# A change to a kernel

A Trainium2 kernel in raw Bass for eight cores. Each change is traced through the code before it is run; then its result is given, and at the end why.

## The inputs

From the reference program:

~~~python
kernel_name = 'mk_seq_preln_d1_jaxref_2048_0d474c'
def setup_inputs(seed: int = 0):
    np.random.seed(seed)
    _w = jnp.asarray
    def _L0_attn_setup():
        import jax, jax.numpy as jnp
        import numpy as np
        HID = 2048
        EXPAND = 2
        INTER = EXPAND * HID
        NH = 64
        HD = 64
        NG = 8
        SS = 128
        CK = 4
        CH = 256
        EPS = 1e-06
        CONV_DIM = INTER + 2 * NG * SS
        PROJ = INTER + CONV_DIM + NH
        B_SZ, SEQ = (2, 2048)
        def segment_sum(x):
            T = x.shape[-1]
            x = jnp.repeat(x[..., None], T, axis=-1)
            x = jnp.where(jnp.tril(jnp.ones((T, T), dtype=bool), k=-1), x, 0.0)
            s = jnp.cumsum(x, axis=-2)
            return jnp.where(jnp.tril(jnp.ones((T, T), dtype=bool), k=0), s, -jnp.inf)
        key = jax.random.key(seed)
        ks = jax.random.split(key, 6)
        sc = 0.02
        return {'input_states': jax.random.normal(ks[0], (B_SZ, SEQ, HID), dtype=jnp.float32), 'in_proj_w': jax.random.normal(ks[1], (HID, PROJ), dtype=jnp.float32) * sc, 'conv_w': jax.random.normal(ks[2], (CK, 1, CONV_DIM), dtype=jnp.float32) * sc, 'conv_b': jnp.zeros((CONV_DIM,), dtype=jnp.float32), 'dt_bias': jnp.ones((NH,), dtype=jnp.float32), 'A_log': jnp.log(jnp.arange(1, NH + 1, dtype=jnp.float32)), 'D': jnp.ones((NH,), dtype=jnp.float32), 'norm_w': jnp.ones((INTER,), dtype=jnp.float32), 'out_proj_w': jax.random.normal(ks[3], (INTER, HID), dtype=jnp.float32) * sc}
    _L0_attn_in = _L0_attn_setup()
    def _L0_ffn_setup():
        import jax, jax.numpy as jnp
        import numpy as np
        D_MODEL = 2048
        D_EXPERT = 8192
        EPS = 1e-08
        def ternary_quant(w):
            scale = jnp.mean(jnp.abs(w)) + EPS
            q = jnp.clip(jnp.round(w / scale), -1.0, 1.0) * scale
            return w + jax.lax.stop_gradient(q - w)
        key = jax.random.key(seed)
        k_x, k_up, k_gate, k_down = jax.random.split(key, 4)
        std_in = 1.0 / np.sqrt(D_MODEL)
        std_exp = 1.0 / np.sqrt(D_EXPERT)
        return {'x': jax.random.normal(k_x, (4, 2048, D_MODEL), dtype=jnp.float32), 'W_up': jax.random.normal(k_up, (D_EXPERT, D_MODEL), dtype=jnp.float32) * std_in, 'W_gate': jax.random.normal(k_gate, (D_EXPERT, D_MODEL), dtype=jnp.float32) * std_in, 'W_down': jax.random.normal(k_down, (D_MODEL, D_EXPERT), dtype=jnp.float32) * std_exp}
    _L0_ffn_in = _L0_ffn_setup()
    _d = {
        "L0_attn_input_states": _L0_attn_in["input_states"],
        "L0_attn_in_proj_w": _L0_attn_in["in_proj_w"],
        "L0_attn_conv_w": _L0_attn_in["conv_w"],
        "L0_attn_conv_b": _L0_attn_in["conv_b"],
        "L0_attn_dt_bias": _L0_attn_in["dt_bias"],
        "L0_attn_A_log": _L0_attn_in["A_log"],
        "L0_attn_D": _L0_attn_in["D"],
        "L0_attn_norm_w": _L0_attn_in["norm_w"],
        "L0_attn_out_proj_w": _L0_attn_in["out_proj_w"],
        "L0_ffn_W_up": _L0_ffn_in["W_up"],
        "L0_ffn_W_gate": _L0_ffn_in["W_gate"],
        "L0_ffn_W_down": _L0_ffn_in["W_down"],
    }
    _x0 = _d["L0_attn_input_states"]
    _d["L0_attn_input_states"] = jax.random.normal(jax.random.fold_in(jax.random.key(seed), 1), (8, 2048, 2048), dtype=_x0.dtype)
    del _x0
    return _d
~~~

## The kernel

This version passes the check below. Parts that the changes do not touch are left out, as marked.

~~~python
import numpy as np
import ml_dtypes
import concourse.bass as bass
import concourse.mybir as mybir
from contextlib import ExitStack
from concourse.bass_utils import run_bass_kernel_spmd
F32 = mybir.dt.float32
BF16 = mybir.dt.bfloat16
AF = mybir.ActivationFunctionType
ALU = mybir.AluOpType
AX = mybir.AxisListType
T = 2048
DM = 2048
INTER = 4096
NH, HDIM, NG, SSZ = 64, 64, 8, 128
CONV_DIM = 6144
PROJ = 10304
DE = 8192
EPS_LN = 1e-5
EPS_RMS = 1e-6
EPS_Q = 1e-8
NSLAB = 48
NW = 11
def make_consts():
    c = {}
    c["ident_b"] = np.eye(128, dtype=ml_dtypes.bfloat16)
    c["cums_pos"] = np.triu(np.ones((128, 128), np.float32))
    c["ones_f"] = np.ones((128, 128), np.float32)
    c["rev_strict"] = np.tril(np.ones((128, 128), np.float32), -1)
    c["mask_neg"] = (-1e30 * np.tril(np.ones((128, 128)), -1)).astype(ml_dtypes.bfloat16)
    ind = np.zeros((128, 8, 128), np.float32)
    for r in range(24):
        ind[r, r % 8] = 1.0
    c["head_ind"] = ind.reshape(128, 1024).astype(ml_dtypes.bfloat16)
    st = np.zeros((128, 128), np.float32)
    st[24:27] = -1.0
    c["minus_rows"] = st.astype(ml_dtypes.bfloat16)
    return c
class K:
    def __init__(self):
        self.nc = bass.Bass("TRN2", target_bir_lowering=False)
        self.ctx = ExitStack()
    def sb(self, name, cols, dt, rows=128):
        return self.ctx.enter_context(self.nc.sbuf_tensor(name, [rows, cols], dt))
    def sem(self, name):
        return self.ctx.enter_context(self.nc.semaphore(name))
    def vb(self, kb, cols):
        o = int(kb * 512)
        return self.M[:, o:o + cols]
    def vf(self, kb, cols):
        return self.vb(kb, 2 * cols).bitcast(F32)
    def build(self):
        nc = self.nc
        inp = lambda n, s, d=F32: nc.dram_tensor(n, list(s), d, kind="ExternalInput").ap()
        scr = lambda n, s, d: nc.dram_tensor(n, list(s), d, kind="Internal").ap()
# ... lines 56 to 63 left out
        const_in = [
            ("ident_b", 128, BF16, 128, None), ("eps128", 4, F32, 128, None),
            ("ones_f", 128, F32, 128, None),
            ("convw", NSLAB * 4, F32, 128, None), ("convb", NSLAB, F32, 128, None),
            ("mask_neg", 128, BF16, 128, None), ("dtb128", NH, F32, 128, 145.25),
            ("dcol", 32, F32, 128, None), ("nwcol", 32, F32, 128, None),
            ("cums_pos", 128, F32, 128, 144), ("rev_strict", 128, F32, 128, 144.5),
            ("alog128", NH, F32, 128, 145.5),
            ("minus_rows", 128, BF16, 128, 173), ("minus_rows", 128, BF16, 128, 173.25),
            ("head_ind", 1024, BF16, 128, 169), ("head_ind", 1024, BF16, 128, 171)]
        self.consts = []
        c, src = {}, {}
        for n, w, d, r, kb in const_in:
            if kb is None:
                c[n] = self.sb("c_" + n, w, d, r)[:, :]
            else:
                c[n] = self.vb(kb, w) if d == BF16 else self.vf(kb, w)
            if n not in src:
                src[n] = inp(n, (r, w), d)
            self.consts.append((c[n], src[n]))
        self.c = c
        self.out = nc.dram_tensor("out", [T, DM], F32, kind="ExternalOutput").ap()
        self.tern_s = scr("tern_s", (192, 128, 2048), BF16)
        self.wo_b = scr("wo_b", (INTER, DM), BF16)
        self.dec_s = scr("dec_s", (8, 2, 8, 3, 8, 128), BF16)
        self.eac_s = scr("eac_s", (8, 2, 8, 8, 128), BF16)
        self.tab_s = scr("tab_s", (8, 128, 3, 128), F32)
        self.ynT_s = scr("ynT_s", (16, 128, 32, 128), BF16)
        self.x1_s = scr("x1_s", (T, DM), F32)
        self.x2T_s = scr("x2T_s", (128, 8, 16, 128), BF16)
        self.c_expa = self.vf(145.75, NH)
        self.sums = self.sb("abs_sums", 256, F32)
        self.c_scal = self.sb("c_scal", 16, F32)
        self.st2 = self.sb("ln_stats", 80, F32)
        self.t1, self.t2 = self.vf(153, 1024), self.vf(157, 1024)
        self.wdt = self.vb(161, 1024)
        self.r1 = self.vf(165, 1024)
        self.tabs = [self.vf(o, 1024) for o in (196, 200, 161)]
        self.split = [self.vb(o, 1024) for o in (181, 183, 189, 191)]
        self.P = self.ctx.enter_context(nc.psum_tensor("pb", [128, 4096], F32))
        self.pb = [self.P[:, i * 512:(i + 1) * 512] for i in range(8)]
# ... lines 105 to 158 left out
        self.ctx.close()
        return nc
    def join(self, e):
        self.phase += 1
        e.drain().then_inc(self.s_phase, 1)
        e.wait_ge(self.s_phase, 5 * self.phase)
    def declare(self):
        s = self.sem
        self.s_const = s("const_landed")
        self.s_jl = [s("job_landed0"), s("job_landed1")]
        self.s_job = s("job_done")
        self.s_vl = s("vector_job_landed")
        self.s_vjob = s("vector_job_done")
        self.s_wow = [s("wo_written0"), s("wo_written1")]
        self.s_jd = [s(f"down_job_landed{i}") for i in range(4)]
        self.s_djob = s("down_job_done")
        self.s_red = s("sums_reduced")
        self.s_sum = s("sums_broadcast")
        self.s_scl = s("mean_done")
        self.s_scal = s("scales_ready")
        self.s_x = [s(f"x_landed{i}") for i in range(3)]
        self.s_lnst = s("ln1_stat_step")
        self.s_lnrs = s("ln1_rstd_step")
# ... lines 182 to 191 left out
        self.s_tg = [s("group_tables_landed0"), s("group_tables_landed1")]
        self.s_wl = [s(f"w_slab_landed{i}") for i in range(NW)]
        self.s_dn = s("slab_done")
        self.s_rel = s("slab_evicted")
# ... lines 196 to 200 left out
        self.s_dmm = s("decay_exponents_done")
        self.s_sm = [s("decay_rows_landed0"), s("decay_rows_landed1")]
        self.s_eac = [s("eac_landed0"), s("eac_landed1")]
        self.s_trd = s("chunk_evicted")
# ... lines 205 to 246 left out
    def act_consts(self, e):
        for dst, src in self.consts:
            e.dma_start(out=dst, in_=src).then_inc(self.s_const, 16)
        e.wait_ge(self.s_const, 16 * len(self.consts))
        e.activation(self.c_expa[:, :], self.c["alog128"], AF.Exp)
    def wtile(self, t):
        if t >= 128:
            return self.wd_in[t - 128]
        return (self.wg_in if t % 2 else self.wu_in)[t // 2]
    def x_buf(self, tt):
        return self.vf(112 + 8 * (tt % 3), 2048)
    def xl1(self, tt):
        return self.vb(136 + 4 * (tt % 2), 2048)
    def xlnT(self):
        return self.vb(0, 32768).rearrange("p (k c) -> p k c", k=16)
    def ln1_bank(self, tt, half):
        return self.pb[4 + 2 * (tt % 2) + half].bitcast(BF16)
# ... lines 264 to 288 left out
    def dve_ln1_evict(self, e, tt):
        e.wait_ge(self.s_lntr, 2 * tt + 1)
        e.tensor_copy(self.xlnT()[:, 0:8, tt * 128:(tt + 1) * 128],
                      self.ln1_bank(tt, 0).rearrange("p (k c) -> p k c", c=128)
                      ).then_inc(self.s_lnevV, 1)
# ... lines 294 to 319 left out
    def w_slot(self, s):
        return self.vb(64 + 4 * (s % NW), 2048)
    def feat(self, j):
        return self.feats()[:, j, :]
    def feats(self):
        return self.vb(112, 9216).rearrange("p (j c) -> p j c", j=6)
    def gates(self):
        return self.vb(130, 6144).rearrange("p (j c) -> p j c", j=4)
    def xc(self, v):
        o = 142 * 512 + 520 * (v % 6)
        return self.M[:, o:o + 517]
    def acc(self, v):
        return self.vf(148.25 + 2.0625 * (v % 2), 514)
    def at(self, kb, q, cols):
        w = cols * 2 / 1024
        return self.vb(kb + w * (q % 2), cols)
    def Ebuf(self, q):
        return self.at(153, q, 1024)
    def Mbuf(self, q):
        return self.at(157, q, 1024)
    def Chbuf(self, q):
        return self.at(161, q, 1024)
    def eac(self, q):
        return self.at(165, q, 1024)
    def mov(self, q):
        return self.at(169, q, 1024)
    def stat(self, q):
        return self.at(173, q, 128)
    def sc(self, q):
        return self.at(173.5, q, 128)
    def btm(self, q):
        return self.at(174, q, 128)
    def hsdt(self, q):
        return self.at(175, q, 1024)
    def hsdt_heads(self, q):
        return self.hsdt(q).rearrange("p (a x d) -> p a x d", a=4, x=4)[:, :, 0:4:3, :]
    def hsdec(self, q):
        return self.at(179, q, 512)
    def S32(self):
        return self.vf(181, 512)
    def Stmp(self):
        return self.vf(183, 512)
    def Spad(self, q):
        return self.at(185, q, 1024)
    def yf(self, q):
        return self.at(189, q, 512)
    def dhs(self, q):
        return self.at(191, q, 512)
    def hg(self, k, q):
        o = 384 * (q // 16 % 2) + 128 * k + q % 16 * 8
        return self.vf(193, 768)[:, o:o + 8]
    def wait_tables(self, e, q):
        e.wait_ge(self.s_tg[q // 16 % 2], 16 * (q // 32 + 1))
    def by_group(self, t):
        return t.rearrange("p (g c h) -> p c g h", g=8, c=16)
    def slabs_of(self, hf):
        return range(5 * hf, 5 * hf + 5)
    def steps_of(self, m, hf):
        return [q for q in (4 * m - 5 + 2 * hf, 4 * m - 4 + 2 * hf) if 0 <= q < 128]
    def pos(self, q):
        return q * 128 % 1536
    def n_upd(self, q):
        return 15 * (q // 16) + min(q % 16, 14) + 1
    def pe_dt(self, e):
        e.wait_ge(self.s_wdt, 16)
        for tt in range(16):
            for k in range(16):
                mm = e.matmul(self.pb[6 + tt // 8][:, (tt % 8) * 64:(tt % 8 + 1) * 64],
# ... lines 388 to 443 left out
    def sp_dt(self, e):
        for k in range(3):
            if k == 0:
                e.wait_ge(self.s_spt, 1)
            else:
                e.wait_ge(self.s_dtA, 3 + k)
            e.dma_start(out=self.tab_s.transpose([2, 1, 0, 3])[k],
                        in_=self.tabs[k].rearrange("p (g c) -> p g c", g=8)).then_inc(self.s_tab, 16)
        for k in (3, 0, 1, 2):
            if k == 3:
                e.wait_ge(self.s_dtA, 7)
            elif k:
                e.wait_ge(self.s_dtV, 4 + k)
            for cp in range(2):
                for g in range(8):
                    r = cp * 64 + g * 8
                    src = self.split[k][r:r + 8, :].rearrange("h (c l) -> h c l", c=8)
                    dst = self.eac_s[:, cp, g] if k == 3 else self.dec_s[:, cp, g, k]
                    e.dma_start(out=dst.transpose([1, 0, 2]), in_=src).then_inc(self.s_tab, 16)
        e.wait_ge(self.s_tab, 16 * 67)
    def pe_fused(self, e):
        e.wait_ge(self.s_dtA, 7)
        e.wait_ge(self.s_dtV, 4)
        for m in range(34):
            for hf in range(2):
                steps = self.steps_of(m, hf)
                for i, j in enumerate(self.slabs_of(hf)):
                    if m < 32:
                        self.pe_slab(e, m, j)
                    if i < 2:
                        for q in steps:
                            if (q - (4 * m - 5)) % 2 == i:
                                self.pe_x1(e, m, q)
                    for q in steps:
                        if i == 2 + 2 * ((q - (4 * m - 5)) % 2):
                            self.pe_x2(e, q)
    def pe_slab(self, e, m, j):
        n = 10 * m + j
        g, tb = divmod(m, 4)
        s = 10 * g + j
        w = self.w_slot(s)
        if tb == 0:
            e.wait_ge(self.s_wl[s % NW], 16 * (s // NW + 1))
        if n >= 3:
            e.wait_ge(self.s_rel, n - 2)
        for k in range(16):
            mm = e.matmul(self.pb[n % 3], w[:, k * 128:(k + 1) * 128],
                          self.xlnT()[:, k, tb * 512:(tb + 1) * 512],
                          start=(k == 0), stop=(k == 15))
        mm.then_inc(self.s_dn, 1)
    def tr_bank(self):
        return self.pb[3].bitcast(BF16)
    def scores(self):
        return self.pb[3][:, 320:448]
    def pe_x1(self, e, m, q):
        p = self.pos(q)
        e.wait_ge(self.s_sil, 6 * min(m, 32))
        if q:
            e.wait_ge(self.s_trd, 3 * q)
        for j in range(5):
            e.transpose(self.tr_bank()[:, j * 128:(j + 1) * 128], self.feat(j)[:, p:p + 128],
                        self.c["ident_b"])
        e.matmul(self.scores(), self.feat(4)[:, p:p + 128], self.feat(5)[:, p:p + 128],
                 start=True, stop=True).then_inc(self.s_x1, 1)
        e.wait_ge(self.s_sm[q % 2], 32 * (q // 2 + 1))
        if q:
            e.wait_ge(self.s_exp, q)
        for b in range(2):
            e.matmul(self.pb[4 + b].rearrange("p (h l) -> p h l", h=4), self.c["ident_b"],
                     self.c["mask_neg"].unsqueeze(1).broadcast_to([128, 4, 128]),
                     start=True, stop=False)
        for b in range(2):
            mm = e.matmul(self.pb[4 + b], self.stat(q), self.mov(q)[:, b * 512:(b + 1) * 512],
                          start=False, stop=True)
        mm.then_inc(self.s_dmm, 1)
    def pe_x2(self, e, q):
        c = q % 16
        e.wait_ge(self.s_dh, q + 1)
        e.wait_ge(self.s_m, q + 1)
        if q:
            e.wait_ge(self.s_yev, q)
        e.matmul(self.pb[6], self.c["ident_b"],
                 self.dhs(q), start=True, stop=False)
        if c:
            e.wait_ge(self.s_ch, q + 1)
            e.wait_ge(self.s_scast, self.n_upd(q - 1))
        for h in range(8):
            y = self.pb[6][:, (h // 2) * 128:(h // 2 + 1) * 128]
            mm = e.matmul(y, self.hsdt(q)[:, h * 128:(h + 1) * 128],
                          self.Mbuf(q)[:, h * 128:(h + 1) * 128], start=False,
                          stop=(c == 0 and h == 7))
            if c:
                mm = e.matmul(y, self.Spad(q)[:, h * 128:(h + 1) * 128],
                              self.Chbuf(q)[:, h * 128:(h + 1) * 128], start=False,
                              stop=(h == 7))
        mm.then_inc(self.s_y, 1)
        e.wait_ge(self.s_hdec, q + 1)
        if q:
            e.wait_ge(self.s_sadd, self.n_upd(q - 1))
        e.matmul(self.pb[7], self.btm(q), self.hsdec(q), start=True, stop=True
                 ).then_inc(self.s_x2, 1)
    def dve_fused(self, e):
        for i in range(2):
            e.memset(self.hsdt(i), 0.0)
            e.memset(self.Spad(i), 0.0).then_inc(self.s_clr, 1)
        for v in range(6):
            e.memset(self.xc(v), 0.0).then_inc(self.s_clr, 1)
        last = None
        for m in range(34):
            for hf in range(2):
                steps = self.steps_of(m, hf)
                if last is not None:
                    self.dve_y(e, last)
                if m + hf and m <= 32 and 6 * m + 3 * hf <= 192:
                    self.dve_conv(e, 6 * m + 3 * hf - 1)
                if steps:
                    self.dve_tr(e, steps[0])
                if m < 32:
                    self.dve_conv(e, 6 * m + 3 * hf)
                if steps:
                    self.dve_job(e, steps[0])
                for q in steps:
                    if q != steps[0]:
                        self.dve_tr(e, q)
                    self.dve_ch(e, q)
                    self.dve_m(e, q)
                if len(steps) == 2 or (steps and m == 33):
                    self.dve_y(e, steps[0])
                last = steps[1] if len(steps) == 2 else (steps[0] if steps and m < 33 else None)
                if m < 32:
                    self.dve_conv(e, 6 * m + 3 * hf + 1)
                if len(steps) == 2:
                    self.dve_job(e, steps[1])
    def conv_width(self, v):
        tb = v // 6 % 4
        return (2 if tb == 0 else 0), (514 if tb == 3 else 512)
    def cw(self, v, k):
        s = self.conv_slab(v)
        return self.c["convw"][:, s * 4 + k:s * 4 + k + 1]
    def conv_slab(self, v):
        g, j = v // 24, v % 6
        return 4 * g + j if j < 4 else 32 + 8 * (j - 4) + g
    def dve_conv(self, e, v):
        lo, hi = self.conv_width(v)
        x, a = self.xc(v), self.acc(v)
        e.wait_ge(self.s_tap, v + 1)
        for i, k in enumerate((0, 2, 3)):
            if i:
                e.wait_ge(self.s_cv, 4 * v + i)
            e.scalar_tensor_tensor(a[:, lo:hi], x[:, lo + k:hi + k], self.cw(v, k), a[:, lo:hi],
                                   ALU.mult, ALU.add).then_inc(self.s_cv, 1)
        if v // 6 % 4 == 3:
            e.memset(x[:, 0:3], 0.0).then_inc(self.s_cv, 1)
        else:
            e.tensor_copy(x[:, 0:3], x[:, 512:515]).then_inc(self.s_cv, 1)
    def dve_tr(self, e, q):
        e.wait_ge(self.s_x1, q + 1)
        if q >= 2:
            e.wait_ge(self.s_x2, q - 1)
        e.tensor_copy(self.sc(q), self.scores()).then_inc(self.s_trd, 1)
        e.tensor_copy(self.btm(q), self.tr_bank()[:, 512:640]).then_inc(self.s_trd, 1)
        self.wait_tables(e, q)
        e.tensor_tensor(self.hsdt_heads(q),
                        self.tr_bank()[:, 0:512].rearrange("p (a x d) -> p a x d", a=4, x=2),
                        self.hg(0, q).rearrange("p (a x) -> p a x", a=4).unsqueeze(3)
                        .broadcast_to([128, 4, 2, 64]), ALU.mult).then_inc(self.s_trd, 1)
    def dve_ch(self, e, q):
        p = self.pos(q)
        e.wait_ge(self.s_eac[q % 2], 16 * (q // 2 + 1))
        h8 = lambda t: t.rearrange("p (h l) -> p h l", h=8)
        e.tensor_tensor(h8(self.Chbuf(q)), h8(self.eac(q)),
                        self.feat(5)[:, p:p + 128].unsqueeze(1).broadcast_to([128, 8, 128]),
                        ALU.mult).then_inc(self.s_ch, 1)
    def dve_m(self, e, q):
        h8 = lambda t: t.rearrange("p (h l) -> p h l", h=8)
        e.wait_ge(self.s_exp, q + 1)
        e.wait_ge(self.s_trd, 3 * q + 1)
        e.tensor_tensor(h8(self.Mbuf(q)), h8(self.Ebuf(q)),
                        self.sc(q).unsqueeze(1).broadcast_to([128, 8, 128]), ALU.mult
                        ).then_inc(self.s_m, 1)
    def dve_y(self, e, q):
        p, c = self.pos(q), q % 16
        e.wait_ge(self.s_y, q + 1)
        e.wait_ge(self.s_rel, 10 * (q // 4 + 1))
        if q >= 2:
            e.wait_ge(self.s_yw[q % 2], 16 * (q // 2))
        e.tensor_tensor(self.yf(q).rearrange("p (j l) -> p j l", j=4),
                        self.pb[6].rearrange("p (j l) -> p j l", j=4),
                        self.gates()[:, :, p:p + 128], ALU.mult).then_inc(self.s_yev, 1)
        if c == 15:
            return
        e.wait_ge(self.s_x2, q + 1)
        if c:
            e.wait_ge(self.s_smul, q - q // 16 * 2)
            e.wait_ge(self.s_scast, self.n_upd(q - 1))
            e.tensor_add(self.S32(), self.Stmp(), self.pb[7]).then_inc(self.s_sadd, 1)
        else:
            if q:
                e.wait_ge(self.s_scast, self.n_upd(q - 1))
            e.tensor_copy(self.S32(), self.pb[7]).then_inc(self.s_sadd, 1)
    def act_fused(self, e):
        e.wait_ge(self.s_clr, 8)
        e.wait_ge(self.s_tab, 16 * 67)
        self.load_job(e, 0)
        last = None
        for m in range(34):
            for hf in range(2):
                steps = self.steps_of(m, hf)
                v, n = 6 * m + 3 * hf, 10 * m + 5 * hf
                if last is not None:
                    self.act_state(e, last)
                if m + hf and v <= 192:
                    self.act_silu(e, v - 1)
                job = 3 * (2 * m + hf)
                if m < 32:
                    self.act_job(e, job)
                    self.act_evict(e, v, n)
                for q in steps:
                    self.act_exp(e, q)
                if m < 32:
                    self.act_silu(e, v)
                    self.act_job(e, job + 1)
                    self.act_gate(e, n + 1)
                    self.act_evict(e, v + 1, n + 2)
                if len(steps) == 2:
                    self.act_state(e, steps[0])
                if m < 32:
                    self.act_silu(e, v + 1)
                    self.act_job(e, job + 2)
                    self.act_gate(e, n + 3)
                    self.store_wo(e, job + 2)
                    self.act_evict(e, v + 2, n + 4)
                last = steps[-1] if steps and m < 33 else None
        for i in range(2):
            e.wait_ge(self.s_wow[i], 16 * 32)
    def job_buf(self, i):
        return self.vf(196 + 4 * (i % 2), 1024)
    def job_out(self, i):
        return self.vb(196 + 4 * (i % 2), 1024)
    def wo_half(self, dram, w):
        return dram[w // 2 * 128:w // 2 * 128 + 128, w % 2 * 1024:w % 2 * 1024 + 1024]
    def sum_col(self, t, half):
        o = 128 * (t % 2) + t // 2 * 2 + half
        return self.sums[:, o:o + 1]
    def load_job(self, e, i):
        n, k = divmod(i, 3)
        if i > 4 and (i - 2) % 3 == 2:
            e.wait_ge(self.s_wow[i % 2], 16 * len([w for w in range(2, i - 1, 3) if w % 2 == i % 2]))
        src = self.wo_half(self.wo, n) if k == 2 else self.wtile(2 * n + k)[:, 0:1024]
        e.dma_start(out=self.job_buf(i), in_=src).then_inc(self.s_jl[i % 2], 16)
    def act_job(self, e, i):
        n, k = divmod(i, 3)
        e.wait_ge(self.s_jl[i % 2], 16 * (i // 2 + 1))
        if k < 2:
            e.activation(self.job_out(i), self.job_buf(i), AF.Abs,
                         accum_out=self.sum_col(2 * n + k, 0)).then_inc(self.s_job, 1)
        else:
            e.activation(self.job_out(i), self.job_buf(i), AF.Identity,
                         scale=self.c["nwcol"][:, n // 2:n // 2 + 1]).then_inc(self.s_job, 1)
        if i < 191:
            if i:
                e.wait_ge(self.s_job, i)
            self.load_job(e, i + 1)
    def store_wo(self, e, i):
        e.wait_ge(self.s_job, i + 1)
        e.dma_start(out=self.wo_half(self.wo_b, i // 3), in_=self.job_out(i)
                    ).then_inc(self.s_wow[i % 2], 16)
    def dve_job(self, e, q):
        e.wait_ge(self.s_vl, 16 * (q + 1))
        e.tensor_reduce(self.sum_col(q, 1), self.vf(108, 1024), axis=AX.X, op=ALU.add,
                        apply_absolute_value=True).then_inc(self.s_vjob, 1)
    def load_dve_job(self, e, q):
        if q:
            e.wait_ge(self.s_vjob, q)
        e.dma_start(out=self.vf(108, 1024), in_=self.wtile(q)[:, 1024:2048]).then_inc(self.s_vl, 16)
    def act_evict(self, e, v, n):
        s = self.conv_slab(v)
        lo, hi = self.conv_width(v)
        e.wait_ge(self.s_dn, n + 1)
        if v >= 6:
            e.wait_ge(self.s_cv, 4 * (v - 6) + 4)
        e.activation(self.xc(v)[:, 3:515], self.pb[n % 3], AF.Copy).then_inc(self.s_rel, 1)
        e.wait_ge(self.s_rel, n + 1)
        e.activation(self.acc(v)[:, lo:hi], self.xc(v)[:, lo + 1:hi + 1], AF.Identity,
                     scale=self.cw(v, 1), bias=self.c["convb"][:, s:s + 1]).then_inc(self.s_tap, 1)
    def act_silu(self, e, v):
        m, j = v // 6, v % 6
        lo, hi = self.conv_width(v)
        a = 512 * m - 2 + lo
        e.wait_ge(self.s_cv, 4 * v + 3)
        if m >= 3:
            e.wait_ge(self.s_x2, 4 * m - 8)
        if a % 1536 == 1534:
            e.activation(self.feat(j)[:, 1534:1536], self.acc(v)[:, lo:lo + 2], AF.Silu)
            lo, a = lo + 2, a + 2
        e.activation(self.feat(j)[:, a % 1536:a % 1536 + hi - lo], self.acc(v)[:, lo:hi], AF.Silu
                     ).then_inc(self.s_sil, 1)
    def act_gate(self, e, n):
        m, j = n // 10, (n % 10) // 2
        e.wait_ge(self.s_dn, n + 1)
        if m >= 3:
            e.wait_ge(self.s_yev, 4 * m - 8)
        p = 512 * m % 1536
        e.activation(self.gates()[:, self.gate_of(n % 10), p:p + 512], self.pb[n % 3], AF.Silu
                     ).then_inc(self.s_rel, 1)
    def gate_of(self, j):
        return (1, 3, 6, 8).index(j)
    def act_exp(self, e, q):
        e.wait_ge(self.s_dmm, q + 2)
        if q >= 2:
            e.wait_ge(self.s_m, q - 1)
        e.activation(self.Ebuf(q), self.P[:, 2048:3072], AF.Exp).then_inc(self.s_exp, 1)
    def act_state(self, e, q):
        if q % 16 == 15:
            return
        e.wait_ge(self.s_sadd, self.n_upd(q))
        e.activation(self.Spad(q + 1).rearrange("p (a x d) -> p a x d", a=4, x=4)[:, :, 0:4:3, :],
                     self.S32().rearrange("p (a x d) -> p a x d", a=4, x=2), AF.Copy
                     ).then_inc(self.s_scast, 1)
    def load_w(self, e, s):
        e.dma_start(out=self.w_slot(s), in_=self.wps[s]).then_inc(self.s_wl[s % NW], 16)
    def pool_ln1(self, e):
        e.dma_start(out=self.wdt, in_=self.wdt_in).then_inc(self.s_wdt, 16)
        for s in range(NW):
            if s in (0, 3):
                e.wait_ge(self.s_lnx, 8 + 5 * (s // 3))
            self.load_w(e, s)
    def pool_fused(self, e):
        e.wait_ge(self.s_tab, 16 * 67)
        for m in range(34):
            for hf in range(2):
                for q in self.steps_of(m, hf):
                    first = (q - (4 * m - 5)) % 2 == 0
                    if first:
                        self.pool_smult(e, q)
                    self.pool_step(e, m, q)
                    if not first:
                        self.pool_smult(e, q)
                if m % 4 == 3 and m < 32:
                    for j in self.slabs_of(hf):
                        s = 10 * (m // 4) + j + NW
                        if s < 80:
                            e.wait_ge(self.s_dn, 10 * m + j + 1)
                            self.load_w(e, s)
    def pool_step(self, e, m, q):
        p, g = self.pos(q), q // 16
        e.wait_ge(self.s_sil, 6 * min(m, 32))
        if q >= 2:
            e.wait_ge(self.s_x2, q - 1)
        e.tensor_tensor(self.dhs(q).rearrange("p (j l) -> p j l", j=4),
                        self.feats()[:, 0:4, p:p + 128],
                        self.c["dcol"][:, 4 * g:4 * g + 4].unsqueeze(2).broadcast_to([128, 4, 128]),
                        ALU.mult).then_inc(self.s_dh, 1)
        e.wait_ge(self.s_trd, 3 * q + 3)
        self.wait_tables(e, q)
        e.tensor_tensor(self.hsdec(q).rearrange("p (a x d) -> p a x d", a=4, x=2),
                        self.hsdt_heads(q),
                        self.hg(1, q).rearrange("p (a x) -> p a x", a=4).unsqueeze(3)
                        .broadcast_to([128, 4, 2, 64]), ALU.mult).then_inc(self.s_hdec, 1)
    def pool_smult(self, e, q):
        c = q % 16
        if c in (0, 15):
            return
        e.wait_ge(self.s_sadd, self.n_upd(q - 1))
        self.wait_tables(e, q)
        e.tensor_tensor(self.Stmp().rearrange("p (h d) -> p h d", h=8),
                        self.S32().rearrange("p (h d) -> p h d", h=8),
                        self.hg(2, q).unsqueeze(2).broadcast_to([128, 8, 64]),
                        ALU.mult).then_inc(self.s_smul, 1)
    def sp_fused(self, e):
        self.load_tables(e, 0)
        for i in range(2):
            self.load_step(e, i)
        self.load_dve_job(e, 0)
        for q in range(128):
            if q < 127:
                self.load_dve_job(e, q + 1)
            e.wait_ge(self.s_yev, q + 1)
            e.dma_start(out=self.ynT_s[q % 16][:, q // 16 * 4:q // 16 * 4 + 4, :],
                        in_=self.yf(q).rearrange("p (j l) -> p j l", j=4)
                        ).then_inc(self.s_yw[q % 2], 16)
            if q + 2 < 128:
                self.load_step(e, q + 2)
            if q % 16 == 3 and q < 112:
                e.wait_ge(self.s_x2, q // 16 * 16)
                self.load_tables(e, q // 16 + 1)
        for i in range(2):
            e.wait_ge(self.s_yw[i], 16 * 64)
    def load_tables(self, e, g):
        e.dma_start(out=self.vf(193, 768)[:, 384 * (g % 2):384 * (g % 2) + 384],
                    in_=self.tab_s[g].rearrange("p k c -> p (k c)")).then_inc(self.s_tg[g % 2], 16)
    def load_step(self, e, q):
        g, c = divmod(q, 16)
        if q >= 2:
            e.wait_ge(self.s_dmm, q)
            e.wait_ge(self.s_ch, q - 1)
        e.dma_start(out=self.stat(q)[0:24, :],
                    in_=self.dec_s[c // 2, c % 2, g].rearrange("k h l -> (k h) l")).then_inc(self.s_sm[q % 2], 16)
        e.dma_start(out=self.mov(q)[24:27, :],
                    in_=self.dec_s[c // 2, c % 2, g].rearrange("k h l -> k (h l)")).then_inc(self.s_sm[q % 2], 16)
        e.dma_start(out=self.eac(q),
                    in_=self.eac_s[c // 2, c % 2, g].rearrange("h l -> (h l)").unsqueeze(0)
                    .broadcast_to([128, 1024])).then_inc(self.s_eac[q % 2], 16)
    def wo_slab(self, k):
        return self.vb(4 * k, 2048)
    def yn_buf(self, tt):
        return self.vb(176 + 8 * (tt % 2), 4096)
    def xr_buf(self, tt):
        return self.vf(160 + 8 * (tt % 2), 2048)
    def xl2(self):
        return self.vb(192, 2048)
    def xT(self):
        return self.vb(128, 16384).rearrange("p (t k c) -> p t k c", t=8, k=16)
    def x2_stage(self, tt):
        return self.xT()[:, tt % 2]
    def x2_dst(self, tt):
        return self.x2_stage(tt) if tt < 8 else self.xT()[:, tt - 8]
    def tok(self, dram, tt):
        r = (tt + 8) % 16 * 128
        return dram[r:r + 128, :]
    def wait_x2_free(self, e, tt):
        if tt >= 8:
            for i in range(2):
                e.wait_ge(self.s_x2w[i], 16 * 4)
        elif tt >= 2:
            e.wait_ge(self.s_x2w[tt % 2], 16 * (tt // 2))
    def sp_out(self, e):
# ... lines 871 to 880 left out
    def gram(self, tt):
        return self.pb[5][:, (tt % 2) * 128:(tt % 2 + 1) * 128]
    def pe_out_mm(self, e, u, k):
        tt, db = divmod(u, 4)
        y = self.yn_buf(tt)[:, k * 128:(k + 1) * 128]
        mm = e.matmul(self.pb[u % 5], y, self.wo_slab(k)[:, db * 512:(db + 1) * 512],
# ... lines 887 to 889 left out
        if db == 0:
            mm = e.matmul(self.gram(tt), y, y, start=(k == 0 and tt != 1),
                          stop=(k == 31 and tt != 0))
            if k == 31:
                mm.then_inc(self.s_gram, 1)
    def pe_out(self, e):
        for k in range(32):
            e.wait_ge(self.s_wo[k], 16)
            for u in range(5):
                if k == 0 and u % 4 == 0:
                    e.wait_ge(self.s_yn[u // 4], 16)
                self.pe_out_mm(e, u, k)
# ... lines 902 to 904 left out
        for u in range(5, 64):
            tt, db = divmod(u, 4)
            e.wait_ge(self.s_oadd, u - 4)
            if db == 0:
# ... lines 909 to 912 left out
            if db == 2:
                if tt >= 2:
                    e.wait_ge(self.s_oevV, tt - 1)
                    e.wait_ge(self.s_oevA, tt - 1)
                else:
                    e.wait_ge(self.s_scal, 1)
                self.pe_ln2_transpose(e, tt - 1, self.pt)
# ... lines 920 to 965 left out
    def dve_ln2_evict(self, e, tt, banks):
        e.wait_ge(self.s_otr, 2 * tt + 1)
        self.wait_x2_free(e, tt)
        e.tensor_copy(self.x2_dst(tt)[:, 0:8, :], banks[0].rearrange("p (k c) -> p k c", c=128)
                      ).then_inc(self.s_oevV, 1)
    def act_ln2_evict(self, e, tt, banks):
        e.wait_ge(self.s_otr, 2 * tt + 2)
        self.wait_x2_free(e, tt)
        e.activation(self.x2_dst(tt)[:, 8:16, :], banks[1].rearrange("p (k c) -> p k c", c=128),
                     AF.Copy).then_inc(self.s_oevA, 1)
# ... lines 976 to 1034 left out
    def ring(self, t):
        return self.vb(160 + 4 * (t % 4), 2048)
    def w_stage(self, t):
        return self.vf(176 + 8 * (t % 2), 2048)
    def h(self, es):
        return self.vb(2 * es, 1024)
    def x1_piece(self, v):
        return self.vf(196 + 2 * (v % 4), 512)
    def up_banks(self, n):
        return 4 * ((n + 1) % 2)
# ... lines 1045 to 1165 left out
    def dve_ffn(self, e):
        for half in range(2):
# ... lines 1168 to 1176 left out
            for m in range(32):
                db, g8 = divmod(m, 8)
                if half == 0 and m < 31:
                    self.quantise(e, 130 + 2 * m)
                    self.quantise(e, 131 + 2 * m)
# ... lines 1182 to 1189 left out
    def out_piece(self, dram, v):
        half, db, j = v // 32, v // 8 % 4, v % 8
        r = half * 1024 + (j + 4) % 8 * 128
        return dram[r:r + 128, db * 512:(db + 1) * 512]
# ... lines 1194 to 1198 left out
    def down_buf(self, i):
        return self.vf((152, 156, 196, 200)[i % 4], 1024)
    def load_down_job(self, e, i):
        e.dma_start(out=self.down_buf(i),
                    in_=self.wd_in[i // 2][:, i % 2 * 1024:i % 2 * 1024 + 1024]
                    ).then_inc(self.s_jd[i % 4], 16)
    def act_down_jobs(self, e, part):
        for i in range(128 * part // 40, 128 * (part + 1) // 40):
            e.wait_ge(self.s_jd[i % 4], 16 * (i // 4 + 1))
            e.activation(self.down_buf(i).bitcast(BF16)[:, 0:1024], self.down_buf(i), AF.Abs,
                         accum_out=self.sums[:, i:i + 1]).then_inc(self.s_djob, 1)
            if i and i + 3 < 128:
                e.wait_ge(self.s_djob, i)
                self.load_down_job(e, i + 3)
    def act_ffn(self, e):
        for half in range(2):
            for n in range(64):
                b = self.up_banks(n)
                e.wait_ge(self.s_umm, 64 * half + n + 1)
                e.activation(self.h(n), self.P[:, b * 512:(b + 2) * 512], AF.Silu,
                             scale=self.c_scal[:, 7:8]).then_inc(self.s_usil, 1)
                if half == 0 and n == 3:
                    self.act_scales(e, 2, 3, self.pb[self.up_banks(4) + 2])
            if half == 0:
# ... lines 1223 to 1235 left out
def slabs(w):
    w = np.asarray(w, np.float32).reshape(64, 128, 16, 128)
    return np.ascontiguousarray(w.transpose(0, 3, 2, 1)).reshape(64, 128, 2048)
def pieces(w):
    w = np.asarray(w, np.float32).T.reshape(16, 4, 128, 4, 512)
    return np.ascontiguousarray(w.transpose(3, 0, 2, 1, 4)).reshape(64, 128, 2048)
def in_slabs(w):
    w = np.asarray(w, np.float32)
    cols = []
    for g in range(NG):
        hs = [INTER + g * 512 + j * 128 for j in range(4)]
        gate = [g * 512 + j * 128 for j in range(4)]
        bc = [2 * INTER + g * 128, 2 * INTER + NG * SSZ + g * 128]
        cols += [hs[0], gate[0], hs[1], gate[1], hs[2], hs[3], gate[2], bc[0], gate[3], bc[1]]
    s = np.stack([w[:, o:o + 128] for o in cols]).reshape(80, 16, 128, 128)
    return np.ascontiguousarray(s.transpose(0, 2, 1, 3)).reshape(80, 128, 2048)
def prep_base(L0_attn_in_proj_w, L0_attn_conv_w, L0_attn_conv_b, L0_attn_dt_bias,
              L0_attn_A_log, L0_attn_D, L0_attn_norm_w, L0_attn_out_proj_w,
              L0_ffn_W_up, L0_ffn_W_gate, L0_ffn_W_down):
    rep = lambda v: np.ascontiguousarray(
        np.repeat(np.asarray(v, np.float32)[None, :], 128, 0))
    by_slab = lambda v, n: np.ascontiguousarray(np.asarray(v, np.float32).reshape(n, 128).T)
    convw = np.ascontiguousarray(
        np.asarray(L0_attn_conv_w, np.float32)[:, 0, :].reshape(4, NSLAB, 128)
        .transpose(2, 1, 0).reshape(128, NSLAB * 4))
    wdt = np.asarray(L0_attn_in_proj_w, np.float32)[:, PROJ - NH:].reshape(16, 128, NH)
    base = {
        "wps": in_slabs(L0_attn_in_proj_w),
        "wdt": np.ascontiguousarray(wdt.transpose(1, 0, 2)).reshape(128, 16 * NH),
        "convw": convw, "convb": by_slab(L0_attn_conv_b, NSLAB),
        "dtb128": rep(L0_attn_dt_bias), "alog128": rep(L0_attn_A_log),
        "dcol": by_slab(np.repeat(np.asarray(L0_attn_D, np.float32), HDIM), 32),
        "nwcol": by_slab(L0_attn_norm_w, 32),
        "wo": np.asarray(L0_attn_out_proj_w, np.float32),
        "wu": slabs(L0_ffn_W_up), "wg": slabs(L0_ffn_W_gate), "wd": pieces(L0_ffn_W_down),
    }
    base["eps128"] = np.ascontiguousarray(np.repeat(
        np.array([[EPS_Q, EPS_LN, EPS_RMS, 1.0]], np.float32), 128, 0))
    base.update(make_consts())
    return base
# ... lines 1276 to 1288 left out
~~~

## The check

Each version is built for the chip and then run in the instruction-level simulator with its race detector on. The run must end, and the outputs must be finite and agree with the reference within bounds. A version can fail by a data race, a semaphore race, a deadlock, NaN or inf, wrong values, a read of memory that it has not written, or a refusal by the build. The simulator fills memory that was never written with NaN and refuses most reads of bytes that still belong to an earlier tile.

## Change 1, to the kernel above

~~~diff
--- before.py
+++ after.py
@@ -20,7 +20,7 @@
 EPS_RMS = 1e-6
 EPS_Q = 1e-8
 NSLAB = 48
-NW = 11
+NW = 10
 def make_consts():
     c = {}
     c["ident_b"] = np.eye(128, dtype=ml_dtypes.bfloat16)
@@ -165,11 +165,11 @@
     def declare(self):
         s = self.sem
         self.s_const = s("const_landed")
-        self.s_jl = [s("job_landed0"), s("job_landed1")]
+        self.s_jl = [s(f"job_landed{i}") for i in range(3)]
         self.s_job = s("job_done")
         self.s_vl = s("vector_job_landed")
         self.s_vjob = s("vector_job_done")
-        self.s_wow = [s("wo_written0"), s("wo_written1")]
+        self.s_wow = s("wo_written")
         self.s_jd = [s(f"down_job_landed{i}") for i in range(4)]
         self.s_djob = s("down_job_done")
         self.s_red = s("sums_reduced")
@@ -375,7 +375,8 @@
     def slabs_of(self, hf):
         return range(5 * hf, 5 * hf + 5)
     def steps_of(self, m, hf):
-        return [q for q in (4 * m - 5 + 2 * hf, 4 * m - 4 + 2 * hf) if 0 <= q < 128]
+        return [(i, q) for i, q in enumerate(range(4 * m - 5 + 2 * hf, 4 * m - 3 + 2 * hf))
+                if 0 <= q < 128]
     def pos(self, q):
         return q * 128 % 1536
     def n_upd(self, q):
@@ -466,17 +467,19 @@
         e.wait_ge(self.s_dtV, 4)
         for m in range(34):
             for hf in range(2):
-                steps = self.steps_of(m, hf)
+                steps = dict(self.steps_of(m, hf))
+                ahead = dict(self.steps_of(m, hf + 1))
                 for i, j in enumerate(self.slabs_of(hf)):
                     if m < 32:
                         self.pe_slab(e, m, j)
-                    if i < 2:
-                        for q in steps:
-                            if (q - (4 * m - 5)) % 2 == i:
-                                self.pe_x1(e, m, q)
-                    for q in steps:
-                        if i == 2 + 2 * ((q - (4 * m - 5)) % 2):
-                            self.pe_x2(e, q)
+                    if i < 2 and i in steps:
+                        self.pe_x1(e, m, steps[i])
+                    if i == 2 and 0 in steps:
+                        self.pe_x2(e, steps[0])
+                    if 2 <= i < 4 and i - 2 in ahead:
+                        self.pe_decay(e, ahead[i - 2])
+                    if i == 4 and 1 in steps:
+                        self.pe_x2(e, steps[1])
     def pe_slab(self, e, m, j):
         n = 10 * m + j
         g, tb = divmod(m, 4)
@@ -505,6 +508,7 @@
                         self.c["ident_b"])
         e.matmul(self.scores(), self.feat(4)[:, p:p + 128], self.feat(5)[:, p:p + 128],
                  start=True, stop=True).then_inc(self.s_x1, 1)
+    def pe_decay(self, e, q):
         e.wait_ge(self.s_sm[q % 2], 32 * (q // 2 + 1))
         if q:
             e.wait_ge(self.s_exp, q)
@@ -551,29 +555,31 @@
         last = None
         for m in range(34):
             for hf in range(2):
-                steps = self.steps_of(m, hf)
+                steps = dict(self.steps_of(m, hf))
+                v = 6 * m + 3 * hf
                 if last is not None:
                     self.dve_y(e, last)
-                if m + hf and m <= 32 and 6 * m + 3 * hf <= 192:
-                    self.dve_conv(e, 6 * m + 3 * hf - 1)
-                if steps:
+                if 0 in steps:
                     self.dve_tr(e, steps[0])
+                    self.dve_ch(e, steps[0])
+                    self.dve_m(e, steps[0])
                 if m < 32:
-                    self.dve_conv(e, 6 * m + 3 * hf)
-                if steps:
+                    self.dve_conv(e, v)
+                if 0 in steps:
                     self.dve_job(e, steps[0])
-                for q in steps:
-                    if q != steps[0]:
-                        self.dve_tr(e, q)
-                    self.dve_ch(e, q)
-                    self.dve_m(e, q)
-                if len(steps) == 2 or (steps and m == 33):
+                if 1 in steps:
+                    self.dve_tr(e, steps[1])
+                    self.dve_ch(e, steps[1])
+                    self.dve_m(e, steps[1])
+                if 0 in steps:
                     self.dve_y(e, steps[0])
-                last = steps[1] if len(steps) == 2 else (steps[0] if steps and m < 33 else None)
                 if m < 32:
-                    self.dve_conv(e, 6 * m + 3 * hf + 1)
-                if len(steps) == 2:
+                    self.dve_conv(e, v + 1)
+                if 1 in steps:
                     self.dve_job(e, steps[1])
+                if m < 32:
+                    self.dve_conv(e, v + 2)
+                last = steps.get(1)
     def conv_width(self, v):
         tb = v // 6 % 4
         return (2 if tb == 0 else 0), (514 if tb == 3 else 512)
@@ -644,42 +650,47 @@
     def act_fused(self, e):
         e.wait_ge(self.s_clr, 8)
         e.wait_ge(self.s_tab, 16 * 67)
-        self.load_job(e, 0)
+        for i in range(3):
+            self.load_job(e, i)
         last = None
         for m in range(34):
             for hf in range(2):
-                steps = self.steps_of(m, hf)
-                v, n = 6 * m + 3 * hf, 10 * m + 5 * hf
+                steps, ahead = dict(self.steps_of(m, hf)), dict(self.steps_of(m, hf + 1))
+                v, n, job = 6 * m + 3 * hf, 10 * m + 5 * hf, 3 * (2 * m + hf)
+                if m < 32:
+                    self.act_evict(e, v, n)
                 if last is not None:
                     self.act_state(e, last)
-                if m + hf and v <= 192:
-                    self.act_silu(e, v - 1)
-                job = 3 * (2 * m + hf)
                 if m < 32:
                     self.act_job(e, job)
-                    self.act_evict(e, v, n)
-                for q in steps:
-                    self.act_exp(e, q)
-                if m < 32:
+                    self.act_gate(e, n + 1)
+                    if 0 < job:
+                        self.load_job(e, job + 2)
                     self.act_silu(e, v)
-                    self.act_job(e, job + 1)
-                    self.act_gate(e, n + 1)
                     self.act_evict(e, v + 1, n + 2)
-                if len(steps) == 2:
+                    self.load_job(e, job + 3)
+                if 0 in ahead:
+                    self.act_exp(e, ahead[0])
+                if 0 in steps:
                     self.act_state(e, steps[0])
                 if m < 32:
+                    self.act_job(e, job + 1)
+                    self.act_evict(e, v + 2, n + 3)
+                    self.load_job(e, job + 4)
+                if 1 in ahead:
+                    self.act_exp(e, ahead[1])
+                if m < 32:
+                    self.act_job(e, job + 2)
+                    self.act_gate(e, n + 4)
+                    self.store_wo(e, job + 2)
                     self.act_silu(e, v + 1)
-                    self.act_job(e, job + 2)
-                    self.act_gate(e, n + 3)
-                    self.store_wo(e, job + 2)
-                    self.act_evict(e, v + 2, n + 4)
-                last = steps[-1] if steps and m < 33 else None
-        for i in range(2):
-            e.wait_ge(self.s_wow[i], 16 * 32)
+                    self.act_silu(e, v + 2)
+                last = steps.get(1)
+        e.wait_ge(self.s_wow, 16 * 64)
     def job_buf(self, i):
-        return self.vf(196 + 4 * (i % 2), 1024)
+        return self.vf((104, 196, 200)[i % 3], 1024)
     def job_out(self, i):
-        return self.vb(196 + 4 * (i % 2), 1024)
+        return self.vb((104, 196, 200)[i % 3], 1024)
     def wo_half(self, dram, w):
         return dram[w // 2 * 128:w // 2 * 128 + 128, w % 2 * 1024:w % 2 * 1024 + 1024]
     def sum_col(self, t, half):
@@ -687,27 +698,27 @@
         return self.sums[:, o:o + 1]
     def load_job(self, e, i):
         n, k = divmod(i, 3)
-        if i > 4 and (i - 2) % 3 == 2:
-            e.wait_ge(self.s_wow[i % 2], 16 * len([w for w in range(2, i - 1, 3) if w % 2 == i % 2]))
+        if n >= 64:
+            return
+        if k == 2 and n:
+            e.wait_ge(self.s_wow, 16 * n)
+        elif n:
+            e.wait_ge(self.s_job, i - 2)
         src = self.wo_half(self.wo, n) if k == 2 else self.wtile(2 * n + k)[:, 0:1024]
-        e.dma_start(out=self.job_buf(i), in_=src).then_inc(self.s_jl[i % 2], 16)
+        e.dma_start(out=self.job_buf(i), in_=src).then_inc(self.s_jl[k], 16)
     def act_job(self, e, i):
         n, k = divmod(i, 3)
-        e.wait_ge(self.s_jl[i % 2], 16 * (i // 2 + 1))
+        e.wait_ge(self.s_jl[k], 16 * (n + 1))
         if k < 2:
             e.activation(self.job_out(i), self.job_buf(i), AF.Abs,
                          accum_out=self.sum_col(2 * n + k, 0)).then_inc(self.s_job, 1)
         else:
             e.activation(self.job_out(i), self.job_buf(i), AF.Identity,
                          scale=self.c["nwcol"][:, n // 2:n // 2 + 1]).then_inc(self.s_job, 1)
-        if i < 191:
-            if i:
-                e.wait_ge(self.s_job, i)
-            self.load_job(e, i + 1)
     def store_wo(self, e, i):
         e.wait_ge(self.s_job, i + 1)
         e.dma_start(out=self.wo_half(self.wo_b, i // 3), in_=self.job_out(i)
-                    ).then_inc(self.s_wow[i % 2], 16)
+                    ).then_inc(self.s_wow, 16)
     def dve_job(self, e, q):
         e.wait_ge(self.s_vl, 16 * (q + 1))
         e.tensor_reduce(self.sum_col(q, 1), self.vf(108, 1024), axis=AX.X, op=ALU.add,
@@ -747,7 +758,7 @@
         e.activation(self.gates()[:, self.gate_of(n % 10), p:p + 512], self.pb[n % 3], AF.Silu
                      ).then_inc(self.s_rel, 1)
     def gate_of(self, j):
-        return (1, 3, 6, 8).index(j)
+        return (1, 4, 6, 9).index(j)
     def act_exp(self, e, q):
         e.wait_ge(self.s_dmm, q + 2)
         if q >= 2:
@@ -772,12 +783,11 @@
         e.wait_ge(self.s_tab, 16 * 67)
         for m in range(34):
             for hf in range(2):
-                for q in self.steps_of(m, hf):
-                    first = (q - (4 * m - 5)) % 2 == 0
-                    if first:
+                for i, q in self.steps_of(m, hf):
+                    if i == 0:
                         self.pool_smult(e, q)
                     self.pool_step(e, m, q)
-                    if not first:
+                    if i:
                         self.pool_smult(e, q)
                 if m % 4 == 3 and m < 32:
                     for j in self.slabs_of(hf):
@@ -813,8 +823,11 @@
     def sp_fused(self, e):
         self.load_tables(e, 0)
         for i in range(2):
-            self.load_step(e, i)
+            self.load_decays(e, i)
+            self.load_eac(e, i)
         self.load_dve_job(e, 0)
+        for q in range(2, 4):
+            self.load_decays(e, q)
         for q in range(128):
             if q < 127:
                 self.load_dve_job(e, q + 1)
@@ -823,7 +836,9 @@
                         in_=self.yf(q).rearrange("p (j l) -> p j l", j=4)
                         ).then_inc(self.s_yw[q % 2], 16)
             if q + 2 < 128:
-                self.load_step(e, q + 2)
+                self.load_eac(e, q + 2)
+            if q + 4 < 128:
+                self.load_decays(e, q + 4)
             if q % 16 == 3 and q < 112:
                 e.wait_ge(self.s_x2, q // 16 * 16)
                 self.load_tables(e, q // 16 + 1)
@@ -832,15 +847,20 @@
     def load_tables(self, e, g):
         e.dma_start(out=self.vf(193, 768)[:, 384 * (g % 2):384 * (g % 2) + 384],
                     in_=self.tab_s[g].rearrange("p k c -> p (k c)")).then_inc(self.s_tg[g % 2], 16)
-    def load_step(self, e, q):
+    def load_decays(self, e, q):
         g, c = divmod(q, 16)
         if q >= 2:
             e.wait_ge(self.s_dmm, q)
+        e.dma_start(out=self.stat(q)[0:24, :],
+                    in_=self.dec_s[c // 2, c % 2, g].rearrange("k h l -> (k h) l")
+                    ).then_inc(self.s_sm[q % 2], 16)
+        e.dma_start(out=self.mov(q)[24:27, :],
+                    in_=self.dec_s[c // 2, c % 2, g].rearrange("k h l -> k (h l)")
+                    ).then_inc(self.s_sm[q % 2], 16)
+    def load_eac(self, e, q):
+        g, c = divmod(q, 16)
+        if q >= 2:
             e.wait_ge(self.s_ch, q - 1)
-        e.dma_start(out=self.stat(q)[0:24, :],
-                    in_=self.dec_s[c // 2, c % 2, g].rearrange("k h l -> (k h) l")).then_inc(self.s_sm[q % 2], 16)
-        e.dma_start(out=self.mov(q)[24:27, :],
-                    in_=self.dec_s[c // 2, c % 2, g].rearrange("k h l -> k (h l)")).then_inc(self.s_sm[q % 2], 16)
         e.dma_start(out=self.eac(q),
                     in_=self.eac_s[c // 2, c % 2, g].rearrange("h l -> (h l)").unsqueeze(0)
                     .broadcast_to([128, 1024])).then_inc(self.s_eac[q % 2], 16)
@@ -1246,7 +1266,7 @@
         hs = [INTER + g * 512 + j * 128 for j in range(4)]
         gate = [g * 512 + j * 128 for j in range(4)]
         bc = [2 * INTER + g * 128, 2 * INTER + NG * SSZ + g * 128]
-        cols += [hs[0], gate[0], hs[1], gate[1], hs[2], hs[3], gate[2], bc[0], gate[3], bc[1]]
+        cols += [hs[0], gate[0], hs[1], hs[2], gate[1], hs[3], gate[2], bc[0], bc[1], gate[3]]
     s = np.stack([w[:, o:o + 128] for o in cols]).reshape(80, 16, 128, 128)
     return np.ascontiguousarray(s.transpose(0, 2, 1, 3)).reshape(80, 128, 2048)
 def prep_base(L0_attn_in_proj_w, L0_attn_conv_w, L0_attn_conv_b, L0_attn_dt_bias,
~~~

### Trace

1. The hunks, in order:
- `NW` 11→10: slots `64 + 4*(s % NW)`, the `s_wl` list.
- `s_jl` becomes three semaphores, `s_wow` one.
- `steps_of` yields (i, q) pairs.
- `pe_fused` places x1, x2 and a new `pe_decay`, split out of `pe_x1` (banks 4 and 5).
- `dve_fused` reorders tr/ch/m/conv/job/y.
- `act_fused` reorders evict, gate, silu, exp, state and jobs; job buffers are 104/196/200 KiB.
- `load_job`, `act_job`: new waits; `store_wo`: increments the single `s_wow`.
- `gate_of` becomes (1,4,6,9) and `in_slabs` reorders columns.
- `pool_fused` uses i.
- `load_step` splits into `load_decays` (four ahead) and `load_eac` (two ahead).

2. Weight slots. Ten slots occupy 64..104 KiB. The Pool reload is `s = 10*(m//4)+j+NW`, so slot j, after `s_dn >= 10*m+j+1` with m%4==3, the last use of that slab. At m=3, j=0: s=10, wait 31. PE asks `s_wl[0] >= 32` for s=10. Last: m=27 loads up to s=79, and m=31 loads none. Slots and counts agree.

3. Does the 104 KiB job buffer overlap anything? `vf(104,1024)` is 104..108 KiB, and the DVE job buffer is 108..112. Slot 10 no longer exists. The three first loads follow `s_tab >= 16*67`, so the stores from tabs 196 and 200 have landed. Phases after this one write 104 through `wo_slab(26)`, and their loads are in left-out lines; ACT's own tail waits `s_wow >= 1024`.

4. Job rotation. i%3 equals k. For half h, job=3h. After `act_job(3h)` comes `load_job(3h+2)` (h>0), waiting `s_wow >= 16h`: stores 0..h-1 are issued in earlier halves. `load_job(3h+3)` waits `s_job >= 3h+1`, satisfied by job 3h, the buffer's last reader; `load_job(3h+4)` waits 3h+2. `act_job` waits `s_jl[k] >= 16(n+1)`. At h=63, loads 192 and 193 have n=64 and return. Can increments of two DMAs mix on `s_wow`? Store h follows job 3h+2, whose load waited for 16h, so only one store is in flight. On `s_jl[k]` a new load follows the job that consumed the old one. The Trainium skill's warning that DMAs in flight sharing one semaphore can satisfy a wait early therefore does not bite.

5. Slab order. Columns are now hs0, g0, hs1, hs2, g1 | hs3, g2, B, C, g3. ACT evicts n, n+2, n+3 as v, v+1, v+2 and gates n+1, n+4. With j=v%6, 0..3 are hs, 4 is B and 5 is C; gate positions 1,4,6,9 match. `s_rel` rises in slab order, so PE's `s_rel >= n-2` still means that bank n%3 is free.

6. acc has two buffers. `evict(v)` writes acc parity v after silu(v-2) and silu(v-1), issued at the end of the previous half. `evict(v+1)` follows silu(v-1). `evict(v+2)` follows silu(v). ACT is strict FIFO per the Trainium skill, and each silu waited for `s_cv >= 4v+3`, so DVE is finished with it. DVE runs conv v, v+1, v+2 in order, matching the `s_cv` counts; the last is 191 at (31,1).

7. Step indices. steps(1,0)={1:0}; steps(1,1)={0:1,1:2}; steps(m,2)=range(4m-1,4m+1)=steps(m+1,0). Hence ahead at (0,1) is {1:0}, so decay(0) and exp(0) run there; ahead at (1,0) is {0:1,1:2}. At the end, steps(33,0)={0:127}, ahead at (32,1) is {0:127}, and dve_y(127) runs directly. Every q gets x1, decay, x2, exp, m and y exactly once.

8. Is decay(0) too early for banks 4/5 or the rows? It waits `s_sm[0] >= 32`, fed by `load_decays(0)`, which SP issues after `s_tab >= 16*67` at the end of `sp_dt`. That trails the table work. `act_exp` waiting q+2 shows that `s_dmm` starts at 1: in the passing code exp(0) can only follow decay(0), and decay(1) waits for exp(0). So `load_decays(q)` with `s_dmm >= q` means decay(q-2) has read its mov and stat. Decay(0) also passed its `s_sm` wait before load 2 increments that semaphore.

9. Exp buffers. decay(q) waits `s_exp >= q`, so banks 4 and 5 have been read. exp(q) waits `s_m >= q-1`, so Ebuf of q-2 has been consumed. Decays for ahead1 need exp(ahead0), which ACT issues before `evict(v+2)`; no backward edge appears here.

10. Does a cycle exist? Take m=10, hf=0: steps {0:35,1:36}, ahead {0:37,1:38}, n=100, v=60, last 34.
- DVE starts with y(34), needing x2(34), last in PE's previous half, and smul(34) from Pool. It then does tr/ch/m(35); exp(35) was in the previous half.
- ACT evicts 100 and does state(34), gate 101 and silu(60). conv(60) needs only tap 61, already given.
- PE x2(35) needs yev 35 and scast of 34, both earlier. decay(37) needs load 37 from SP iteration 33; decay(38) needs iteration 34, after y(34).
- Exp(37) needs m(35). state(35) needs y(35), which DVE reaches after conv(60), job(35) and tr/ch/m(36); x1(36) sits at slab 1 and exp(36) was earlier.
- Slab 103 follows decay(37), evict 103 follows, and exp(38) needs m(36). x2(36) needs yev and scast of 35, then DVE conv(61), job(36), conv(62) and ACT's two silus finish.
- SP iteration 35 waits vjob 36 (job 35), yev 36, s_ch 36 and dmm 39 (decay 37), all available. No wait points forward in a closed ring.

11. SP prologue: could `load_decays(3)` block? It needs dmm 3, decay(1) at (1,0), i=2, which needs exp(0) and load 1 already queued. No SP load beyond it is needed first: job 0 and eac 0, 1 are queued earlier. decay(4) needs iteration 0: vjob 1 at (1,0) and y(0) at (1,1). The start clears.

12. Feature ring. x1 waits `s_sil >= 6*min(m,32)`; steps at (m,1) reach token 512m-128 and block m-1 ends at 512m-2. silu of block m waits `s_x2 >= 4m-8`, covering q up to 4m-9, already executed. The next x1 waits `s_trd >= 3q` on bank 3. eac reload waits for ch of q-2. Both orderings hold.

13. Weighing. No fault followed from the printed lines. The riskiest new access is the early write of banks 4/5 and read of mov by `pe_decay`, closed by `e.wait_ge(self.s_exp, q)` together with the `s_sm` and `s_dmm` waits. Residual doubt lies in left-out users of 104 KiB and of `s_wow`. The forecast is a pass.

Verdict before the run: it passes the check (chance of passing: 83 in 100).

### Result

The version passed the check. It also gave the right result on a Trainium2 chip.

## Why change 1 passed

A near version deadlocked:

~~~text
DeadlockException: Deadlock detected!
simulate(): machine quiescent with 5 timeline(s) still parked — deadlock:
  Core 0: ACT waits for DVE, DVE waits for ACT.
  Core 0: ACT is stuck at I-33499 (EventSemaphore, just before kernel.py:766): m_done (Sem160) is 0 and must be >= 1. DVE I-27169 (TensorTensor, kernel.py:627) would add 1, but comes 16 instructions after I-27153, where DVE is stuck; 127 more instructions would add to it.
[cut]
~~~

From that version to this one:

~~~diff
--- before.py
+++ after.py
@@ -469,5 +469,5 @@
             for hf in range(2):
                 steps = dict(self.steps_of(m, hf))
-                ahead = dict(self.steps_of(m, hf + 2))
+                ahead = dict(self.steps_of(m, hf + 1))
                 for i, j in enumerate(self.slabs_of(hf)):
                     if m < 32:
@@ -656,5 +656,5 @@
         for m in range(34):
             for hf in range(2):
-                steps, ahead = dict(self.steps_of(m, hf)), dict(self.steps_of(m, hf + 2))
+                steps, ahead = dict(self.steps_of(m, hf)), dict(self.steps_of(m, hf + 1))
                 v, n, job = 6 * m + 3 * hf, 10 * m + 5 * hf, 3 * (2 * m + hf)
                 if m < 32:
~~~

The place that could most easily break is how far ahead ACT issues `act_exp`. `act_exp(q)` holds the in-order ACT queue at `e.wait_ge(self.s_m, q - 1)`, because the two Ebuf copies alternate and `dve_m(q-2)` must have read its copy. `steps_of(m, hf + 1)` puts exp(q+2) beside steps q. `dve_m(q)` depends on taps from evictions ACT has already issued, so ACT can always be released.

With `hf + 2`, ACT at (0,1) gets {0:1, 1:2} and reaches exp(2), which needs `s_m >= 1`, that is `dve_m(0)`. DVE runs that at (1,0), but only after `dve_conv(6)`, which waits for `s_tap >= 7`. `act_evict(6)`, which supplies it, opens ACT's half (1,0), behind exp(2).

The message matches: `m_done` is 0 and must be 1. From the tap wait of conv(6), the code emits 7 instructions for conv, 5 for `dve_tr(0)`, 2 for `dve_ch(0)` and 2 waits before the `dve_m(0)` multiply, which therefore comes 16 later, the gap from I-27153 to I-27169. The instruction I-27153 itself is not named, so its identity as this wait is likely.

The rule comes from the code, with ACT's strict FIFO from the Trainium skill's ScalarE, VectorE and GpSimdE queues.

The trace in hindsight. The forecast was right. Steps 9 and 10 decided it: exp(q) needs m(q-2), and at m=10 "Exp(37) needs m(35)" and "exp(38) needs m(36)" both fall within the same DVE half, ahead of any conv that needs a later eviction. Step 10 traced only a middle half; the first trip, where the near version stops at exp(2), was not run by hand for ACT against DVE, though step 7 printed the indices. Step 3 rested in part on left-out users of 104 KiB, and step 13 kept a doubt about possible left-out users of 104 KiB and of `s_wow`; the pass settles both for this kernel in the simulator, and the correct chip run agrees.

To carry over. When a change issues a producer further ahead on an in-order queue, check for the first trips that the consumer freeing its two-slot buffer does not sit behind work that the same queue issues only after the producer.
